# A change to a kernel

A Trainium2 kernel in Tile for eight cores. Each change is traced through the code before it is run; then its result is given, and at the end why.

## The inputs

From the reference program:

~~~python
kernel_name = 'mk_decoder_preln_d1_seqx_r4_385c3f'
~~~

The reference program's inputs, by name, type and shape, before any split over the cores:

~~~text
x: bfloat16 [8, 256, 512]
ctx_2048: bfloat16 [8, 256, 512]
L0_attn_Wq: bfloat16 [512, 512]
L0_attn_bq: bfloat16 [512]
L0_attn_Wk: bfloat16 [512, 512]
L0_attn_bk: bfloat16 [512]
L0_attn_Wv: bfloat16 [512, 512]
L0_attn_bv: bfloat16 [512]
L0_attn_Wo: bfloat16 [512, 512]
L0_attn_bo: bfloat16 [512]
L0_xattn_ssm_kernel: bfloat16 [32, 512]
L0_xattn_D: bfloat16 [32]
L0_ffn_w_router: bfloat16 [8, 512]
L0_ffn_w1: bfloat16 [8, 352, 512]
L0_ffn_w2: bfloat16 [8, 512, 352]
L0_ffn_w3: bfloat16 [8, 352, 512]
~~~

## The kernel

This version passes the check below.

~~~python
import math
import ml_dtypes
import numpy as np
import concourse.bass as bass
from concourse import mybir
from concourse.libnrt import ArmIdentity, PhysicalAddress, get_dma_mask_from_physical
BF = mybir.dt.bfloat16
F32 = mybir.dt.float32
ALU = mybir.AluOpType
ACT = mybir.ActivationFunctionType
AX = mybir.AxisListType
H, D, E = 16, 32, 512
NX, FE = 8, 352
CAP = 64
OFF = [0, 8, 15, 21, 26, 30, 33, 35, 36]
def input_shard_spec():
    batch = (("core_a", "core_b", "hbm"), None, None)
    return {"x": batch, "ctx_2048": batch}
def _slopes():
    start = 2 ** (-(2 ** -(math.log2(H) - 3)))
    return [start * start**i for i in range(H)]
def _aug_rows():
    bf = ml_dtypes.bfloat16
    a = np.zeros((128, 4, 2, 128), np.float32)
    sl = np.asarray(_slopes(), np.float32)
    for g in range(4):
        for c in range(4):
            a[32 * g + c, c] = 1.0
            a[32 * g + 4 + c, c] = 1.0
            rest = (sl[4 * c + g] * np.arange(256, dtype=np.float32)).reshape(2, 128)
            for r in range(3):
                term = rest.astype(bf).astype(np.float32)
                a[32 * g + 8 + r, c] = term
                rest = rest - term
    return a.astype(bf)
def kernel(tc, ins, outs):
    nc = tc.nc
    out = outs[0]
    slopes = _slopes()
    from contextlib import ExitStack
    with ExitStack() as es:
        cst = es.enter_context(tc.tile_pool(name="cst", bufs=1))
        wts = es.enter_context(tc.tile_pool(name="wts", bufs=1))
        big = es.enter_context(tc.tile_pool(name="big", bufs=1))
        wk = es.enter_context(tc.tile_pool(name="wk", bufs=2))
        sm = es.enter_context(tc.tile_pool(name="sm", bufs=4))
        dr = es.enter_context(tc.tile_pool(name="dr", bufs=1, space=bass.MemoryType.DRAM))
        pp = es.enter_context(tc.tile_pool(name="pp", bufs=7, space=bass.MemoryType.PSUM))
        es.enter_context(tc.manual_schedule())
        def ps(shape=(128, 512), dt=F32, tag="ps"):
            return pp.tile(list(shape), dt, tag=tag, name=tag, bufs={"ps": 6, "acc": 2}[tag])
        xin = big.tile([128, 2, E], BF, name="xin", tag="xin")
        nc.sync.dma_start(out=xin[:, 0, :], in_=ins["x"][0, 0:128, :])
        nc.scalar.dma_start(out=xin[:, 1, :], in_=ins["x"][0, 128:256, :])
        wqkvo = {}
        def load_w(n):
            w = wts.tile([128, 4, E], BF, name=n, tag=n)
            nc.sync.dma_start_transpose(out=w[:], in_=ins["L0_attn_" + n][:, :])
            wqkvo[n] = w
        kern = big.tile([32, 640], BF, name="kern")
        dcol = big.tile([32, 1], BF, name="dcol")
        brow = cst.tile([1, 2, E], BF, name="brow")
        bqk8 = cst.tile([8, 128], BF, name="bqk8")
        wrow = cst.tile([8, E], BF, name="wrow")
        aug_d = nc.inline_tensor(_aug_rows(), name="aug_rows")
        aug = cst.tile([128, 4, 2, 128], BF, name="aug")
        load_w("Wq")
        for i, n in enumerate(("bq", "bk")):
            nc.scalar.dma_start(out=bqk8[4 * i : 4 * i + 4, :], in_=ins["L0_attn_" + n][:].rearrange("(c p) -> c p", p=128))
        nc.scalar.dma_start(out=kern[:, 128:640], in_=ins["L0_xattn_ssm_kernel"][:, :])
        nc.scalar.dma_start(out=dcol[:], in_=ins["L0_xattn_D"][:].rearrange("(h o) -> h o", o=1))
        load_w("Wk")
        ctxT = big.tile([128, 4, 256], BF, name="ctxT")
        nc.sync.dma_start_transpose(out=ctxT[:], in_=ins["ctx_2048"][0])
        load_w("Wv")
        for i, n in enumerate(("bv", "bo")):
            nc.sync.dma_start(out=brow[0:1, i, :], in_=ins["L0_attn_" + n][:].rearrange("(o e) -> o e", o=1))
        nc.sync.dma_start(out=aug[:], in_=aug_d[:, :, :, :])
        nc.sync.dma_start(out=wrow[:], in_=ins["L0_ffn_w_router"][:, :])
        dist = cst.tile([128, 384], F32, name="dist")
        nc.gpsimd.iota(dist[:, 0:128], pattern=[[1, 128]], base=0, channel_multiplier=0,
                       allow_small_or_imprecise_dtypes=True)
        nc.gpsimd.iota(dist[:, 128:384], pattern=[[1, 256]], base=0, channel_multiplier=0,
                       allow_small_or_imprecise_dtypes=True)
        nc.gpsimd.affine_select(out=dist[:, 0:128], in_=dist[:, 0:128], pattern=[[-1, 128]], compare_op=ALU.is_ge,
                                fill=-1e30, base=0, channel_multiplier=1)
        nc.gpsimd.affine_select(out=dist[:, 128:384], in_=dist[:, 128:384], pattern=[[-1, 256]], compare_op=ALU.is_ge,
                                fill=-1e30, base=128, channel_multiplier=1)
        ident = cst.tile([128, 128], BF, name="ident")
        nc.gpsimd.memset(ident[:], 1.0)
        nc.gpsimd.affine_select(out=ident[:], in_=ident[:], pattern=[[-1, 128]], compare_op=ALU.is_equal,
                                fill=0.0, base=0, channel_multiplier=1)
        flip = cst.tile([128, 128], BF, name="flip")
        nc.gpsimd.memset(flip[:], 1.0)
        nc.gpsimd.affine_select(out=flip[:], in_=flip[:], pattern=[[1, 128]], compare_op=ALU.is_equal,
                                fill=0.0, base=-127, channel_multiplier=1)
        cmask = cst.tile([128, 1, 128], BF, name="cmask")
        nc.gpsimd.memset(cmask[:], 0.0)
        before = cst.tile([128, 128], BF, name="before")
        slots = cst.tile([128, NX, CAP], BF, name="slots")
        onec = cst.tile([128, 1], BF, name="onec")
        zeros = cst.tile([128, 512], BF, name="zeros")
        nc.vector.memset(zeros[:], 0.0)
        mhalf = cst.tile([128, 1], F32, name="mhalf")
        nc.vector.memset(mhalf[:], -0.5)
        ones = cst.tile([1, 128], BF, name="ones")
        nc.vector.memset(ones[:], 1.0)
        mm = big.tile([128, 2, 4, 32], BF, name="mm")
        nc.vector.memset(mm[:], 0.0)
        nc.vector.memset(mm[:, :, :, 8:11], 1.0)
        nc.vector.memset(kern[:, 0:128], 0.0)
        bias = big.tile([128, H, 384], F32, name="bias", tag="bias")
        def bias_rows(h0, h1):
            for h in range(h0, h1):
                nc.vector.tensor_scalar(bias[:, h, :], dist[:], float(slopes[h]), None, ALU.mult)
        def fill(n):
            p = ps(tag="acc")
            for _ in range(n):
                nc.tensor.matmul(p[:], lhsT=zeros[:, 0:128], rhs=zeros[:], start=True, stop=True)
        class LN:
            def __init__(self, src, name, dst=None):
                self.src = src
                self.st = sm.tile([128, 6], F32, name="st", tag="st")
                self.mv = sm.tile([128, 2], F32, name="mv", tag="mv")
                self.ve = sm.tile([128, 1], F32, name="ve", tag="ve")
                self.rs = sm.tile([128, 1], F32, name="rs", tag="rs")
                self.y = wk.tile([128, E], BF, name=name, tag="lnout", bufs=2)[:] if dst is None else dst
            def stats(self):
                nc.vector.bn_stats(self.st[:], self.src)
                nc.vector.bn_aggr(self.mv[:], self.st[:])
                nc.vector.tensor_scalar(self.ve[:], self.mv[:, 1:2], 1e-5, None, ALU.add)
                nc.gpsimd.tensor_tensor(self.rs[:], self.ve[:], mhalf[:], ALU.pow)
                return self
            def apply(self):
                nc.vector.tensor_scalar(self.y, self.src, self.mv[:, 0:1], self.rs[:], ALU.subtract, ALU.mult)
                return self
            def transposed(self, dst):
                p = ps((128, 4, 128), BF)
                for c in range(4):
                    nc.tensor.transpose(p[:, c, :], self.y[:, c * 128 : (c + 1) * 128], ident[:])
                nc.scalar.copy(dst, p[:])
        xnT = big.tile([128, 4, 256], BF, name="xnT", tag="xnT")
        bias_rows(0, 4)
        fill(9)
        l0 = LN(xin[:, 0, :], "xn")
        l1 = LN(xin[:, 1, :], "xn")
        l0.stats()
        l1.stats()
        l0.apply()
        l1.apply()
        nc.gpsimd.affine_select(out=cmask[:, 0, :], in_=cmask[:, 0, :], pattern=[[1, 128]], compare_op=ALU.is_ge,
                                fill=-1e30, base=0, channel_multiplier=-1)
        va = big.tile([128, 2, H, 33], BF, name="va")
        nc.gpsimd.memset(va[:, :, :, 32:33], 1.0)
        nc.gpsimd.memset(before[:], 1.0)
        nc.gpsimd.affine_select(out=before[:], in_=before[:], pattern=[[1, 128]], compare_op=ALU.is_gt,
                                fill=0.0, base=0, channel_multiplier=-1)
        nc.gpsimd.iota(slots[:], pattern=[[0, NX], [1, CAP]], base=-128, channel_multiplier=0,
                       allow_small_or_imprecise_dtypes=True)
        nc.gpsimd.memset(onec[:], 1.0)
        l0.transposed(xnT[:, :, 0:128])
        l1.transposed(xnT[:, :, 128:256])
        scale = 1.0 / math.sqrt(D)
        bqkT = cst.tile([128, 8], F32, name="bqkT")
        p = ps((128, 8), BF)
        nc.tensor.transpose(p[:], bqk8[:], ident[0:8, 0:8])
        nc.vector.tensor_scalar(bqkT[:, 0:4], p[:, 0:4], scale, None, ALU.mult)
        nc.vector.tensor_copy(bqkT[:, 4:8], p[:, 4:8])
        nc.vector.tensor_add(kern[:, 128:129], kern[:, 128:129], dcol[:])
        kscr = dr.tile([32, 640], BF, name="kscr")
        nc.sync.dma_start(out=kscr[:, :], in_=kern[:])
        xp = big.tile([128, 2, E], BF, name="xp")
        for t in range(2):
            nc.sync.dma_start(out=xp[:, t, :],
                              in_=ins["x"][0, t * 128 : (t + 1) * 128].rearrange("(h j) e -> j h e", j=8))
        load_w("Wo")
        toep = big.tile([128, 16, 576], BF, name="toep", tag="toep")
        for p0 in (0, 8):
            for a in range(2):
                src = kscr[2 * p0 + a : 2 * p0 + a + 1, 1:513]
                src = bass.AP(tensor=src.tensor, offset=src.offset, ap=[[1, 64], [1280, 8], [1, 576]])
                nc.sync.dma_start(out=toep[64 * a : 64 * a + 64, p0 : p0 + 8, :], in_=src)
        wq, wkk, wv, wo = (wqkvo[n] for n in ("Wq", "Wk", "Wv", "Wo"))
        w13, w2c, w2pad = {}, {}, []
        def load_w13(e0):
            if e0 == 6:
                v = big.tile([128, 2, 4, 2 * FE], BF, name="w13_6", tag="toep")[:]
            else:
                v = wts.tile([128, 2, 4, 2 * FE], BF, name=f"w13_{e0}")[:]
            for a, n in enumerate(("L0_ffn_w1", "L0_ffn_w3")):
                nc.sync.dma_start_transpose(out=v[:, a], in_=ins[n][e0 : e0 + 2].rearrange("e f h -> (e f) h"))
            for e in (e0, e0 + 1):
                w13[e] = [v[:, a, :, (e - e0) * FE : (e - e0 + 1) * FE] for a in range(2)]
        def load_w2(e0, n):
            v = wts.tile([128, 3, n, E], BF, name=f"w2_{e0}")[:]
            rows = ins["L0_ffn_w2"][e0 : e0 + n].rearrange("e h f -> (e h) f")
            flat = v.rearrange("p a e f -> p a (e f)")
            nc.sync.dma_start_transpose(out=flat[:, 0:2], in_=rows[:, 0:256])
            nc.sync.dma_start_transpose(out=flat[:, 2:3], in_=rows[:, 224:352])
            for e in range(e0, e0 + n):
                w2c[e] = v[:, :, e - e0, :]
        def zero_pad(e0, n):
            for e in range(e0, e0 + n):
                nc.gpsimd.memset(w2c[e][0:32, 2, :], 0.0)
        load_w13(0)
        load_w2(0, 4)
        load_w13(2)
        load_w13(4)
        load_w2(4, 2)
        bias_rows(4, 16)
        qT = big.tile([128, 4, 256], BF, name="qT")
        kT = big.tile([128, 4, 256], BF, name="kT")
        def project(w, c2):
            p = ps((128, 2, 256))
            for cc in range(2):
                c = 2 * c2 + cc
                for k in range(4):
                    nc.tensor.matmul(p[:, cc, :], lhsT=w[:, k, c * 128 : (c + 1) * 128], rhs=xnT[:, k, :],
                                     start=(k == 0), stop=(k == 3), skip_group_check=True)
            return p
        kT2 = big.tile([128, 8, 8, 16], BF, name="kT2", tag="kT2")
        kv = big.tile([128, 8, 36, 16], BF, name="kv")
        y = big.tile([128, 4, 36, 32], BF, name="y")
        def flips():
            src = ctxT[:].rearrange("p l (h a i) -> p l h a i", a=2, i=8)
            for half in range(2):
                p = ps((128, 4, 16, 8))
                for a in range(2):
                    nc.tensor.matmul(p[64 * a : 64 * a + 64], lhsT=flip[:, 64 - 64 * half : 128 - 64 * half],
                                     rhs=src[:, :, :, a, :], start=True, stop=True, skip_group_check=True)
                for l in range(4):
                    nc.scalar.copy(kT2[:, 2 * l + half].rearrange("p i h -> p h i"), p[:, l])
        for c2 in range(2):
            p = project(wq, c2)
            for cc in range(2):
                c = 2 * c2 + cc
                nc.scalar.activation(qT[:, c, :], p[:, cc, :], ACT.Identity, bias=bqkT[:, c : c + 1], scale=scale)
        for c2 in range(2):
            p = project(wkk, c2)
            nc.vector.tensor_tensor(kT[:, 2 * c2 : 2 * c2 + 2, :], p[:],
                                    bqkT[:, 4 + 2 * c2 : 6 + 2 * c2].rearrange("p (c o) -> p c o", o=1)
                                    .to_broadcast([128, 2, 256]), ALU.add)
            if c2 == 0:
                flips()
        mneg = big.tile([128, 2, 4, 4], F32, name="mneg")
        mT = big.tile([128, 256], BF, name="mT")
        PT = big.tile([128, 3, 4, 4, 128], BF, name="PT", tag="PT")
        x1 = big.tile([128, 2, E], F32, name="x1")
        rm = {}
        def rm_mm(t, c0, g0):
            nk = 128 * (t + 1)
            cs = 4 // (t + 1)
            tiles = {g: ps((128, cs, nk)) for g in (g0, g0 + 1)}
            for cc in range(cs):
                for g in tiles:
                    r = slice(32 * g, 32 * g + 32)
                    nc.tensor.matmul(tiles[g][:, cc, :], lhsT=qT[r, c0 + cc, t * 128 : t * 128 + 128],
                                     rhs=kT[r, c0 + cc, 0:nk], start=True, stop=True, skip_group_check=True)
            rm[t, c0, g0] = tiles
        def rm_dve(t, c0, g0):
            nk = 128 * (t + 1)
            cs = 4 // (t + 1)
            for g, tile_ in rm.pop((t, c0, g0)).items():
                for cc in range(cs):
                    c = c0 + cc
                    h = 4 * c + g
                    junk = wk.tile([128, 256], BF, name="junk")
                    nc.vector.tensor_tensor_reduce(
                        out=junk[:, 0:nk], in0=tile_[:, cc, :],
                        in1=bias[:, h, 0:128] if t == 0 else bias[:, h, 128:384],
                        scale=-1.0, scalar=3.0e38, op0=ALU.add, op1=ALU.min,
                        accum_out=mneg[:, t, g, c : c + 1])
        def max_split(t):
            nc.vector.tensor_copy(mm[:, t, :, 0:4], mneg[:, t])
            nc.vector.tensor_tensor(mm[:, t, :, 4:8], mneg[:, t], mm[:, t, :, 0:4], ALU.subtract)
        def max_rows(t):
            p = ps((128, 128), BF)
            nc.tensor.transpose(p[:], mm[:, t].rearrange("p g r -> p (g r)"), ident[:])
            nc.scalar.copy(mT[:, t * 128 : t * 128 + 128], p[:])
        sc = {}
        def scores(t, kt, g0):
            qs = slice(t * 128, t * 128 + 128)
            tiles = {g: ps((128, 4, 128)) for g in (g0, g0 + 1)}
            if kt == t:
                for g in tiles:
                    nc.tensor.matmul(tiles[g][:], lhsT=ident[:], rhs=cmask[:].to_broadcast([128, 4, 128]),
                                     start=True, stop=False, skip_group_check=True)
            for c in range(4):
                for g in tiles:
                    r = slice(32 * g, 32 * g + 32)
                    nc.tensor.matmul(tiles[g][:, c, :], lhsT=kT[r, c, kt * 128 : kt * 128 + 128],
                                     rhs=qT[r, c, qs], start=(kt != t and c == 0), stop=False, skip_group_check=True)
            sc[t, kt, g0] = tiles
        def expo(t, kt, g0):
            qs = slice(t * 128, t * 128 + 128)
            tiles = sc.pop((t, kt, g0))
            for c in range(4):
                for g in tiles:
                    r = slice(32 * g, 32 * g + 32)
                    nc.tensor.matmul(tiles[g][:, c, :], lhsT=aug[r, c, kt, :],
                                     rhs=mT[r, qs], start=False, stop=True, skip_group_check=True)
            for g in tiles:
                nc.scalar.activation(PT[:, t + kt, g], tiles[g][:], ACT.Exp)
        def v_proj(t):
            p = ps(tag="acc")
            nc.tensor.matmul(p[:], lhsT=ones[:], rhs=brow[0:1, 0, :], start=True, stop=False)
            for k in range(4):
                nc.tensor.matmul(p[:], lhsT=xnT[:, k, t * 128 : (t + 1) * 128], rhs=wv[:, k, :],
                                 start=False, stop=(k == 3))
            nc.scalar.copy(va[:, t, :, 0:32], p[:].rearrange("p (h d) -> p h d", d=32))
        pv, oo = {}, {}
        def pv_mm(t):
            for hb in range(2):
                p = pv[t, hb] = ps((128, 8, 33))
                for hh in range(8):
                    h = 8 * hb + hh
                    c, g = h // 4, h % 4
                    for kt in range(t + 1):
                        nc.tensor.matmul(p[:, hh, :], lhsT=PT[:, t + kt, g, c, :], rhs=va[:, kt, h, :],
                                         start=(kt == 0), stop=(kt == t), skip_group_check=True)
        def pv_norm(t):
            o = oo[t] = wk.tile([128, E], BF, name="o")
            for hb in range(2):
                p = pv.pop((t, hb))
                rc = sm.tile([128, 8, 1], F32, name="rc", tag="rc")
                nc.vector.reciprocal(rc[:], p[:, :, 32:33])
                nc.vector.tensor_tensor(o[:, hb * 256 : (hb + 1) * 256].rearrange("p (h d) -> p h d", d=32),
                                        p[:, :, 0:32], rc[:].to_broadcast([128, 8, 32]), ALU.mult)
        def attn_tr(t):
            o = oo.pop(t)
            pT = ps((128, 4, 128), BF)
            for c in range(4):
                nc.tensor.transpose(pT[:, c, :], o[:, c * 128 : (c + 1) * 128], ident[:])
            oT = oo[t] = wk.tile([128, 4, 128], BF, name="oT")
            nc.scalar.copy(oT[:].rearrange("p c (j h) -> p c h j", j=8), pT[:].rearrange("p c (h j) -> p c h j", j=8))
        wo_ps = {}
        def attn_wo(t):
            oT = oo.pop(t)
            p = wo_ps[t] = ps(tag="acc")
            nc.tensor.matmul(p[:], lhsT=ones[:], rhs=brow[0:1, 1, :], start=True, stop=False)
            for c in range(4):
                nc.tensor.matmul(p[:], lhsT=oT[:, c, :], rhs=wo[:, c, :], start=False, stop=(c == 3))
        def residual(t):
            nc.vector.tensor_tensor(x1[:, t, :], wo_ps.pop(t)[:], xp[:, t, :], ALU.add)
        def pairs(engine, i):
            n = 8 - i
            engine.tensor_tensor(kv[:, :, OFF[i] : OFF[i + 1], :], kT2[:, :, i:8, :],
                                 kT2[:, :, i : i + 1, :].to_broadcast([128, 8, n, 16]), ALU.mult)
        def conv(p0, n):
            tiles = [ps((128, 3, 4, 36)) for _ in range(2)]
            for hh in range(n):
                for d in range(-1, 7):
                    ob0 = (d + 1) // 2
                    for a in range(2):
                        r = slice(64 * a, 64 * a + 64)
                        nc.tensor.matmul(
                            tiles[a][:, hh, ob0:4, :],
                            lhsT=toep[r, p0 + hh, (d + 1) * 64 : (d + 1) * 64 + 128],
                            rhs=kv[r, 2 * ob0 - d : 7 - d : 2, :, p0 + hh],
                            start=(d == -1),
                            stop=(d == 6),
                            skip_group_check=True,
                        )
            for a in range(2):
                dst = y[:].rearrange("p l r (h a) -> p a h l r", a=2)[:, a, p0 : p0 + n]
                nc.scalar.copy(dst, tiles[a][:, 0:n])
        x2 = big.tile([128, 2, E], F32, name="x2")
        xn3T = big.tile([128, 4, 256], BF, name="xn3T", tag="xnT")
        cwB = big.tile([128, 2, NX, 128], BF, name="cwB", tag="kT2")
        wrt = cst.tile([128, 4, NX], BF, name="wrt")
        q2s, pacc = {}, {}
        def router_weights():
            p = ps((128, 4, NX), BF)
            for c in range(4):
                nc.tensor.transpose(p[:, c, :], wrow[:, c * 128 : (c + 1) * 128], ident[0:8, 0:8])
            nc.scalar.copy(wrt[:], p[:])
        def q_t(ln, t):
            q2 = q2s[t] = wk.tile([128, 4, 8, 16], BF, name="q2")
            ln.transposed(q2[:].rearrange("p l i h -> p l (i h)"))
        def gate_alloc(t):
            pacc[t] = ps(tag="acc")
        def gate(t, i):
            P, q2 = Pb[:, t], q2s[t]
            hs = slice(16 * t, 16 * t + 16)
            n = 8 - i
            nc.vector.tensor_tensor(P[:, :, i, i:8, :], y[:, :, OFF[i] : OFF[i + 1], hs],
                                    q2[:, :, i : i + 1, :].to_broadcast([128, 4, n, 16]), ALU.mult)
            if i < 7:
                nc.vector.tensor_tensor(P[:, :, i + 1 : 8, i, :], y[:, :, OFF[i] + 1 : OFF[i + 1], hs],
                                        q2[:, :, i + 1 : 8, :], ALU.mult)
        def gate_sum(t, r):
            for l in range(4):
                nc.tensor.matmul(pacc[t][:, l * 128 : (l + 1) * 128], lhsT=Pb[:, t, l, r].rearrange("p j h -> p (j h)"),
                                 rhs=ident[:], start=(r == 0 and l == 0), stop=(r == 7), skip_group_check=True)
        def gate_add(t):
            nc.vector.tensor_tensor(x2[:, t, :], pacc.pop(t)[:], x1[:, t, :], ALU.add)
        xn3 = big.tile([128, 2, E], BF, name="xn3")
        posm = big.tile([128, 2, NX, 1], BF, name="posm")
        cw = big.tile([128, 2, NX, 1], BF, name="cw")
        sel = big.tile([128, 2, NX], BF, name="sel")
        lg = big.tile([128, 2, NX], F32, name="lg")
        m8 = big.tile([128, 2, 8], F32, name="m8")
        count = big.tile([1, 1], F32, name="count")
        counti = big.tile([1, 1], mybir.dt.int32, name="counti")
        def choose(t):
            pl = ps((128, NX))
            for c in range(4):
                nc.tensor.matmul(pl[:], lhsT=xn3T[:, c, t * 128 : t * 128 + 128], rhs=wrt[:, c, :],
                                 start=(c == 0), stop=(c == 3))
            nc.vector.max(m8[:, t], pl[:])
            nc.vector.tensor_scalar(sel[:, t], pl[:], m8[:, t, 1:2], None, ALU.is_ge)
            nc.vector.tensor_copy(lg[:, t], pl[:])
        def rank(t):
            p = ps((128, NX))
            nc.tensor.matmul(p[:], lhsT=before[:], rhs=sel[:, t], start=True, stop=True)
            nc.vector.scalar_tensor_tensor(posm[:, t, :, 0], sel[:, t], -128.0, p[:], ALU.mult, ALU.add)
        def one_hot(t, base):
            d = wk.tile([128, NX, CAP], BF, name="d")
            key = posm[:, t]
            if base:
                key = sm.tile([128, NX, 1], BF, name="key", tag="key")
                nc.vector.tensor_scalar(key[:], posm[:, t], float(-base), None, ALU.add)
                key = key[:]
            nc.vector.tensor_tensor(d[:], slots[:], key.to_broadcast([128, NX, CAP]), ALU.is_equal)
            return d
        def mix(t):
            df = sm.tile([128, 1], F32, name="df", tag="df")
            nc.vector.tensor_tensor(df[:], m8[:, t, 0:1], m8[:, t, 1:2], ALU.subtract)
            th = sm.tile([128, 1], F32, name="th", tag="th")
            nc.scalar.activation(th[:], df[:], ACT.Tanh, scale=0.5)
            eq = sm.tile([128, NX], F32, name="eq", tag="eq")
            nc.vector.tensor_scalar(eq[:], lg[:, t], m8[:, t, 0:1], None, ALU.is_ge)
            wlo = sm.tile([128, 1], F32, name="wlo", tag="wlo")
            nc.vector.tensor_scalar(wlo[:], th[:], -0.5, 0.5, ALU.mult, ALU.add)
            mk = sm.tile([128, NX], F32, name="mk", tag="mk")
            nc.vector.tensor_scalar(mk[:], sel[:, t], wlo[:], None, ALU.mult)
            nc.vector.scalar_tensor_tensor(cw[:, t, :, 0], eq[:], th[:], mk[:], ALU.mult, ALU.add)
        def gather(t, d, tag):
            xg = wts.tile([128, 4, NX, CAP], BF, name="xg", tag=tag)
            for c in range(4):
                p = ps((128, NX, CAP))
                nc.tensor.matmul(p[:], lhsT=xn3[:, t, c * 128 : (c + 1) * 128], rhs=d[:], start=True, stop=True)
                (nc.vector.tensor_copy if c == 1 or c == 3 * t else nc.scalar.copy)(xg[:, c], p[:])
            return xg
        def back_dve(t, d):
            dw = wk.tile([128, NX, CAP], BF, name="dw", bufs=1)
            nc.vector.tensor_tensor(dw[:], d[:], cw[:, t].to_broadcast([128, NX, CAP]), ALU.mult)
            return dw
        def back_pe(dw):
            p = ps((128, 4, 128), BF)
            for q in range(4):
                nc.tensor.transpose(p[:, q, :], dw[:, 2 * q : 2 * q + 2, :].rearrange("p e s -> p (e s)"), ident[:])
            wt = wk.tile([128, 4, 128], BF, name="wt")
            nc.scalar.copy(wt[:], p[:])
            return wt
        fin = big.tile([128, 2, E], BF, name="fin", tag="xin")
        acc = {}
        def gates_mm(xg, q):
            hh = []
            for a in range(2):
                p = ps((128, 3, 2, CAP))
                for e in range(2):
                    for j, f0 in enumerate((0, 128, 224)):
                        for k in range(4):
                            nc.tensor.matmul(p[:, j, e, :], lhsT=w13[2 * q + e][a][:, k, f0 : f0 + 128],
                                             rhs=xg[:, k, 2 * q + e, :],
                                             start=(k == 0), stop=(k == 3), skip_group_check=True)
                hh.append(p)
            s = wk.tile([128, 3, 2, CAP], BF, name="s")
            nc.scalar.activation(s[:], hh[0][:], ACT.Silu)
            return s, hh[1]
        def gates_dve(sh):
            gw = wk.tile([128, 3, 2, CAP], BF, name="gw", bufs=4)
            nc.vector.tensor_tensor(gw[:], sh[0][:], sh[1][:], ALU.mult)
            return gw
        yb_of = []
        def down(t, q, gw):
            p = ps()
            for j in range(3):
                for e in range(2):
                    nc.tensor.matmul(p[CAP * e : CAP * e + CAP], lhsT=gw[:, j, e, :], rhs=w2c[2 * q + e][:, j, :],
                                     start=(j == 0), stop=(j == 2), skip_group_check=True)
            (nc.scalar.copy if q % 2 == 0 else nc.vector.tensor_copy)(yb_of[0][:, t, q, :], p[:])
        def combine(t, wt, first=True):
            if first:
                acc[t] = ps(tag="acc")
            for q in range(4):
                nc.tensor.matmul(acc[t][:], lhsT=wt[:, q, :], rhs=yb_of[0][:, t, q, :],
                                 start=(first and q == 0), stop=(q == 3), skip_group_check=True)
        def finish(t):
            nc.vector.tensor_tensor(fin[:, t, :], acc[t][:], x2[:, t, :], ALU.add)
        def max_count():
            p = ps((1, 2, NX))
            for t in range(2):
                nc.tensor.matmul(p[:, t, :], lhsT=onec[:], rhs=sel[:, t], start=True, stop=True, skip_group_check=True)
            nc.vector.reduce_max(count[:], p[:].rearrange("p t e -> p (t e)"), axis=AX.X)
            nc.vector.tensor_copy(counti[:], count[:])
        rm_mm(0, 0, 0)
        rm_mm(0, 0, 2)
        rm_dve(0, 0, 0)
        rm_dve(0, 0, 2)
        max_split(0)
        for i in range(2, 8):
            pairs(nc.gpsimd, i)
        v_proj(0)
        scores(0, 0, 0)
        rm_mm(1, 0, 0)
        max_rows(0)
        expo(0, 0, 0)
        scores(0, 0, 2)
        expo(0, 0, 2)
        rm_dve(1, 0, 0)
        pairs(nc.vector, 0)
        pairs(nc.vector, 1)
        rm_mm(1, 0, 2)
        rm_dve(1, 0, 2)
        fill(4)
        pv_mm(0)
        pv_norm(0)
        conv(0, 2)
        attn_tr(0)
        rm_mm(1, 2, 0)
        rm_dve(1, 2, 0)
        attn_wo(0)
        conv(2, 3)
        residual(0)
        a0 = LN(x1[:, 0, :], "qn").stats()
        rm_mm(1, 2, 2)
        conv(5, 3)
        a0.apply()
        rm_dve(1, 2, 2)
        max_split(1)
        q_t(a0, 0)
        v_proj(1)
        Pb = big.tile([128, 2, 4, 8, 8, 16], BF, name="P", tag="bias")
        scores(1, 1, 0)
        max_rows(1)
        expo(1, 1, 0)
        scores(1, 1, 2)
        expo(1, 1, 2)
        scores(1, 0, 0)
        expo(1, 0, 0)
        gate_alloc(0)
        for i in range(8):
            gate(0, i)
            gate_sum(0, i)
        gate_add(0)
        b0 = LN(x2[:, 0, :], "xn3", xn3[:, 0, :]).stats()
        scores(1, 0, 2)
        expo(1, 0, 2)
        pre = cst.tile([1, 1], BF, name="pre")
        nc.scalar.activation(pre[:], PT[0:1, 1, 3, 3, 127:128], ACT.Silu)
        b0.apply()
        pv_mm(1)
        yb_of.append(big.tile([128, 2, 4, E], BF, name="yb", tag="PT"))
        router_weights()
        b0.transposed(xn3T[:, :, 0:128])
        zero_pad(0, 4)
        pv_norm(1)
        conv(8, 3)
        attn_tr(1)
        choose(0)
        attn_wo(1)
        rank(0)
        residual(1)
        a1 = LN(x1[:, 1, :], "qn").stats()
        d0 = one_hot(0, 0)
        a1.apply()
        conv(11, 3)
        q_t(a1, 1)
        conv(14, 2)
        load_w13(6)
        load_w2(6, 2)
        xg0 = gather(0, d0, "Wq")
        gate_alloc(1)
        h00 = gates_mm(xg0, 0)
        for i in range(4):
            gate(1, i)
        g00 = gates_dve(h00)
        h01 = gates_mm(xg0, 1)
        for i in range(4, 8):
            gate(1, i)
        for r in range(8):
            gate_sum(1, r)
        gate_add(1)
        b1 = LN(x2[:, 1, :], "xn3", xn3[:, 1, :]).stats()
        b1.apply()
        g01 = gates_dve(h01)
        zero_pad(4, 2)
        down(0, 0, g00)
        down(0, 1, g01)
        b1.transposed(xn3T[:, :, 128:256])
        h02 = gates_mm(xg0, 2)
        choose(1)
        rank(1)
        d1 = one_hot(1, 0)
        g02 = gates_dve(h02)
        xg1 = gather(1, d1, "Wk")
        mix(0)
        dw0 = back_dve(0, d0)
        down(0, 2, g02)
        mix(1)
        h10 = gates_mm(xg1, 0)
        dw1 = back_dve(1, d1)
        wt0 = back_pe(dw0)
        g10 = gates_dve(h10)
        h11 = gates_mm(xg1, 1)
        down(1, 0, g10)
        wt1 = back_pe(dw1)
        max_count()
        g11 = gates_dve(h11)
        h12 = gates_mm(xg1, 2)
        zero_pad(6, 2)
        down(1, 1, g11)
        g12 = gates_dve(h12)
        h03 = gates_mm(xg0, 3)
        down(1, 2, g12)
        g03 = gates_dve(h03)
        h13 = gates_mm(xg1, 3)
        down(0, 3, g03)
        combine(0, wt0)
        g13 = gates_dve(h13)
        finish(0)
        most = nc.values_load(counti[0:1, 0:1], engines=(mybir.EngineType.PE, mybir.EngineType.DVE,
                                                         mybir.EngineType.Activation), min_val=0, max_val=128)
        down(1, 3, g13)
        combine(1, wt1)
        finish(1)
        with tc.If(most > CAP):
            for t in range(2):
                d = one_hot(t, CAP)
                xg = gather(t, d, "Wv")
                wt = back_pe(back_dve(t, d))
                for q in range(4):
                    down(t, q, gates_dve(gates_mm(xg, q)))
                combine(t, wt, first=False)
                finish(t)
        land = dr.tile([2, 8, 128, E], BF, name="land")
        phys = {ArmIdentity(k, n=128).logical: k for k in range(128)}
        dst_rows = [land[t].rearrange("b (h j) e -> b j h e", j=8) for t in range(2)]
        with tc.collective(replica_groups=[list(range(8))], shared_outs=[land[:]], sems=2) as cc:
            for arm in tc.SwitchCoreId([mybir.EngineType.Pool], n=128):
                me = arm.logical % 8
                root = phys[arm.logical - me]
                if me == 0:
                    cc.wait_entry_barrier(synchronizes=[land[:]])
                    counts = [bin(get_dma_mask_from_physical(phys[arm.logical + r], root)).count("1")
                              for r in range(1, 8)]
                    for t in range(2):
                        cc.wait_inc(cc.sems[t], sum(counts), acquire=[land[t]])
                        nc.gpsimd.dma_start(out=out[1:8, t * 128 : (t + 1) * 128].rearrange("b t e -> b (t e)"),
                                            in_=land[t, 1:8].rearrange("b p e -> b (p e)"))
                else:
                    pa = PhysicalAddress.from_phys(root, node_id=arm.node_id_4)
                    for t in range(2):
                        cc.remote_dma(dst_rows[t][me], fin[:, t, :], remote_sem=cc.sems[t], pid=pa.pnc,
                                      routing_id=pa.rid, dma_engine_mask=get_dma_mask_from_physical(int(arm), root))
        for t in range(2):
            nc.scalar.dma_start(out=out[0, t * 128 : (t + 1) * 128].rearrange("(h j) e -> j h e", j=8),
                                in_=fin[:, t, :])
~~~

## The check

Each version is built for the chip and then run in the instruction-level simulator with its race detector on. The run must end, and the outputs must be finite and agree with the reference within bounds. A version can fail by a data race, a semaphore race, a deadlock, NaN or inf, wrong values, a read of memory that it has not written, or a refusal by the build. The simulator fills memory that was never written with NaN and refuses most reads of bytes that still belong to an earlier tile. Tile gives a tile its slot at its first write; tiles of one tag take their slots in the order in which the code first writes them, while other ready work may be reordered; a deadlock over slots is found when the kernel is built.

## Change 1, to the kernel above

~~~diff
--- before.py
+++ after.py
@@ -158,6 +158,8 @@
         nc.gpsimd.iota(slots[:], pattern=[[0, NX], [1, CAP]], base=-128, channel_multiplier=0,
                        allow_small_or_imprecise_dtypes=True)
         nc.gpsimd.memset(onec[:], 1.0)
+        permute = cst.tile([128, 128], BF, name="permute")
+        nc.gpsimd.tensor_copy(permute[:].rearrange("p (j h) -> p j h", j=8), ident[:].rearrange("p (h j) -> p j h", j=8))
         l0.transposed(xnT[:, :, 0:128])
         l1.transposed(xnT[:, :, 128:256])
         scale = 1.0 / math.sqrt(D)
@@ -169,10 +171,6 @@
         nc.vector.tensor_add(kern[:, 128:129], kern[:, 128:129], dcol[:])
         kscr = dr.tile([32, 640], BF, name="kscr")
         nc.sync.dma_start(out=kscr[:, :], in_=kern[:])
-        xp = big.tile([128, 2, E], BF, name="xp")
-        for t in range(2):
-            nc.sync.dma_start(out=xp[:, t, :],
-                              in_=ins["x"][0, t * 128 : (t + 1) * 128].rearrange("(h j) e -> j h e", j=8))
         load_w("Wo")
         toep = big.tile([128, 16, 576], BF, name="toep", tag="toep")
         for p0 in (0, 8):
@@ -184,7 +182,7 @@
         w13, w2c, w2pad = {}, {}, []
         def load_w13(e0):
             if e0 == 6:
-                v = big.tile([128, 2, 4, 2 * FE], BF, name="w13_6", tag="toep")[:]
+                v = big.tile([128, 2, 4, 2 * FE], BF, name="w13_6")[:]
             else:
                 v = wts.tile([128, 2, 4, 2 * FE], BF, name=f"w13_{e0}")[:]
             for a, n in enumerate(("L0_ffn_w1", "L0_ffn_w3")):
@@ -245,7 +243,6 @@
         mneg = big.tile([128, 2, 4, 4], F32, name="mneg")
         mT = big.tile([128, 256], BF, name="mT")
         PT = big.tile([128, 3, 4, 4, 128], BF, name="PT", tag="PT")
-        x1 = big.tile([128, 2, E], F32, name="x1")
         rm = {}
         def rm_mm(t, c0, g0):
             nk = 128 * (t + 1)
@@ -302,7 +299,7 @@
             for g in tiles:
                 nc.scalar.activation(PT[:, t + kt, g], tiles[g][:], ACT.Exp)
         def v_proj(t):
-            p = ps(tag="acc")
+            p = ps(tag="acc" if t == 0 else "ps")
             nc.tensor.matmul(p[:], lhsT=ones[:], rhs=brow[0:1, 0, :], start=True, stop=False)
             for k in range(4):
                 nc.tensor.matmul(p[:], lhsT=xnT[:, k, t * 128 : (t + 1) * 128], rhs=wv[:, k, :],
@@ -333,15 +330,17 @@
                 nc.tensor.transpose(pT[:, c, :], o[:, c * 128 : (c + 1) * 128], ident[:])
             oT = oo[t] = wk.tile([128, 4, 128], BF, name="oT")
             nc.scalar.copy(oT[:].rearrange("p c (j h) -> p c h j", j=8), pT[:].rearrange("p c (h j) -> p c h j", j=8))
-        wo_ps = {}
+        acc = {}
+        def attn_pre(t):
+            acc[t] = ps(tag="acc")
+            nc.tensor.matmul(acc[t][:], lhsT=permute[:], rhs=xin[:, t, :], start=True, stop=False, skip_group_check=True)
+            nc.tensor.matmul(acc[t][:], lhsT=ones[:], rhs=brow[0:1, 1, :], start=False, stop=False,
+                             skip_group_check=True)
         def attn_wo(t):
             oT = oo.pop(t)
-            p = wo_ps[t] = ps(tag="acc")
-            nc.tensor.matmul(p[:], lhsT=ones[:], rhs=brow[0:1, 1, :], start=True, stop=False)
             for c in range(4):
-                nc.tensor.matmul(p[:], lhsT=oT[:, c, :], rhs=wo[:, c, :], start=False, stop=(c == 3))
-        def residual(t):
-            nc.vector.tensor_tensor(x1[:, t, :], wo_ps.pop(t)[:], xp[:, t, :], ALU.add)
+                nc.tensor.matmul(acc[t][:], lhsT=oT[:, c, :], rhs=wo[:, c, :], start=False, stop=(c == 3),
+                                 skip_group_check=True)
         def pairs(engine, i):
             n = 8 - i
             engine.tensor_tensor(kv[:, :, OFF[i] : OFF[i + 1], :], kT2[:, :, i:8, :],
@@ -364,11 +363,9 @@
             for a in range(2):
                 dst = y[:].rearrange("p l r (h a) -> p a h l r", a=2)[:, a, p0 : p0 + n]
                 nc.scalar.copy(dst, tiles[a][:, 0:n])
-        x2 = big.tile([128, 2, E], F32, name="x2")
         xn3T = big.tile([128, 4, 256], BF, name="xn3T", tag="xnT")
-        cwB = big.tile([128, 2, NX, 128], BF, name="cwB", tag="kT2")
         wrt = cst.tile([128, 4, NX], BF, name="wrt")
-        q2s, pacc = {}, {}
+        q2s = {}
         def router_weights():
             p = ps((128, 4, NX), BF)
             for c in range(4):
@@ -377,8 +374,6 @@
         def q_t(ln, t):
             q2 = q2s[t] = wk.tile([128, 4, 8, 16], BF, name="q2")
             ln.transposed(q2[:].rearrange("p l i h -> p l (i h)"))
-        def gate_alloc(t):
-            pacc[t] = ps(tag="acc")
         def gate(t, i):
             P, q2 = Pb[:, t], q2s[t]
             hs = slice(16 * t, 16 * t + 16)
@@ -390,10 +385,8 @@
                                         q2[:, :, i + 1 : 8, :], ALU.mult)
         def gate_sum(t, r):
             for l in range(4):
-                nc.tensor.matmul(pacc[t][:, l * 128 : (l + 1) * 128], lhsT=Pb[:, t, l, r].rearrange("p j h -> p (j h)"),
-                                 rhs=ident[:], start=(r == 0 and l == 0), stop=(r == 7), skip_group_check=True)
-        def gate_add(t):
-            nc.vector.tensor_tensor(x2[:, t, :], pacc.pop(t)[:], x1[:, t, :], ALU.add)
+                nc.tensor.matmul(acc[t][:, l * 128 : (l + 1) * 128], lhsT=Pb[:, t, l, r].rearrange("p j h -> p (j h)"),
+                                 rhs=ident[:], start=False, stop=(r == 7), skip_group_check=True)
         xn3 = big.tile([128, 2, E], BF, name="xn3")
         posm = big.tile([128, 2, NX, 1], BF, name="posm")
         cw = big.tile([128, 2, NX, 1], BF, name="cw")
@@ -443,7 +436,7 @@
                 (nc.vector.tensor_copy if c == 1 or c == 3 * t else nc.scalar.copy)(xg[:, c], p[:])
             return xg
         def back_dve(t, d):
-            dw = wk.tile([128, NX, CAP], BF, name="dw", bufs=1)
+            dw = wk.tile([128, NX, CAP], BF, name="dw")
             nc.vector.tensor_tensor(dw[:], d[:], cw[:, t].to_broadcast([128, NX, CAP]), ALU.mult)
             return dw
         def back_pe(dw):
@@ -454,47 +447,52 @@
             nc.scalar.copy(wt[:], p[:])
             return wt
         fin = big.tile([128, 2, E], BF, name="fin", tag="xin")
-        acc = {}
         def gates_mm(xg, q):
             hh = []
             for a in range(2):
-                p = ps((128, 3, 2, CAP))
-                for e in range(2):
-                    for j, f0 in enumerate((0, 128, 224)):
-                        for k in range(4):
-                            nc.tensor.matmul(p[:, j, e, :], lhsT=w13[2 * q + e][a][:, k, f0 : f0 + 128],
-                                             rhs=xg[:, k, 2 * q + e, :],
-                                             start=(k == 0), stop=(k == 3), skip_group_check=True)
+                p = ps((128, FE))
+                for k in range(4):
+                    for e in range(2):
+                        nc.tensor.matmul(p[CAP * e : CAP * e + CAP], lhsT=xg[:, k, 2 * q + e, :],
+                                         rhs=w13[2 * q + e][a][:, k, :],
+                                         start=(k == 0), stop=(k == 3), skip_group_check=True)
                 hh.append(p)
-            s = wk.tile([128, 3, 2, CAP], BF, name="s")
+            s = wk.tile([128, FE], BF, name="s")
             nc.scalar.activation(s[:], hh[0][:], ACT.Silu)
             return s, hh[1]
         def gates_dve(sh):
-            gw = wk.tile([128, 3, 2, CAP], BF, name="gw", bufs=4)
+            gw = wk.tile([128, FE], BF, name="gw")
             nc.vector.tensor_tensor(gw[:], sh[0][:], sh[1][:], ALU.mult)
             return gw
+        def hidden_t(gw):
+            p = ps((128, 3, 128), BF)
+            for j, f0 in enumerate((0, 128, 224)):
+                nc.tensor.transpose(p[:, j, :], gw[:, f0 : f0 + 128], ident[:])
+            gT = wk.tile([128, 3, 128], BF, name="gT", bufs=3)
+            nc.vector.tensor_copy(gT[:], p[:])
+            return gT
         yb_of = []
         def down(t, q, gw):
             p = ps()
             for j in range(3):
                 for e in range(2):
-                    nc.tensor.matmul(p[CAP * e : CAP * e + CAP], lhsT=gw[:, j, e, :], rhs=w2c[2 * q + e][:, j, :],
+                    nc.tensor.matmul(p[CAP * e : CAP * e + CAP], lhsT=gw[:, j, CAP * e : CAP * e + CAP], rhs=w2c[2 * q + e][:, j, :],
                                      start=(j == 0), stop=(j == 2), skip_group_check=True)
-            (nc.scalar.copy if q % 2 == 0 else nc.vector.tensor_copy)(yb_of[0][:, t, q, :], p[:])
-        def combine(t, wt, first=True):
-            if first:
-                acc[t] = ps(tag="acc")
+            nc.scalar.copy(yb_of[0][:, t, q, :], p[:])
+        def combine(t, wt):
             for q in range(4):
                 nc.tensor.matmul(acc[t][:], lhsT=wt[:, q, :], rhs=yb_of[0][:, t, q, :],
-                                 start=(first and q == 0), stop=(q == 3), skip_group_check=True)
+                                 start=False, stop=(q == 3), skip_group_check=True)
         def finish(t):
-            nc.vector.tensor_tensor(fin[:, t, :], acc[t][:], x2[:, t, :], ALU.add)
+            nc.vector.tensor_copy(fin[:, t, :], acc[t][:])
         def max_count():
             p = ps((1, 2, NX))
             for t in range(2):
                 nc.tensor.matmul(p[:, t, :], lhsT=onec[:], rhs=sel[:, t], start=True, stop=True, skip_group_check=True)
             nc.vector.reduce_max(count[:], p[:].rearrange("p t e -> p (t e)"), axis=AX.X)
             nc.vector.tensor_copy(counti[:], count[:])
+        load_w13(6)
+        load_w2(6, 2)
         rm_mm(0, 0, 0)
         rm_mm(0, 0, 2)
         rm_dve(0, 0, 0)
@@ -503,127 +501,118 @@
         for i in range(2, 8):
             pairs(nc.gpsimd, i)
         v_proj(0)
+        rm_mm(1, 0, 0)
+        rm_dve(1, 0, 0)
         scores(0, 0, 0)
-        rm_mm(1, 0, 0)
         max_rows(0)
         expo(0, 0, 0)
         scores(0, 0, 2)
         expo(0, 0, 2)
-        rm_dve(1, 0, 0)
+        rm_mm(1, 0, 2)
+        rm_dve(1, 0, 2)
+        attn_pre(0)
+        v_proj(1)
+        rm_mm(1, 2, 0)
+        rm_dve(1, 2, 0)
         pairs(nc.vector, 0)
         pairs(nc.vector, 1)
-        rm_mm(1, 0, 2)
-        rm_dve(1, 0, 2)
-        fill(4)
         pv_mm(0)
         pv_norm(0)
-        conv(0, 2)
+        rm_mm(1, 2, 2)
         attn_tr(0)
-        rm_mm(1, 2, 0)
-        rm_dve(1, 2, 0)
-        attn_wo(0)
-        conv(2, 3)
-        residual(0)
-        a0 = LN(x1[:, 0, :], "qn").stats()
-        rm_mm(1, 2, 2)
-        conv(5, 3)
-        a0.apply()
         rm_dve(1, 2, 2)
         max_split(1)
-        q_t(a0, 0)
-        v_proj(1)
         Pb = big.tile([128, 2, 4, 8, 8, 16], BF, name="P", tag="bias")
+        conv(0, 2)
+        attn_wo(0)
+        a0 = LN(acc[0][:], "qn").stats()
         scores(1, 1, 0)
         max_rows(1)
         expo(1, 1, 0)
         scores(1, 1, 2)
+        a0.apply()
         expo(1, 1, 2)
+        conv(2, 3)
         scores(1, 0, 0)
         expo(1, 0, 0)
-        gate_alloc(0)
-        for i in range(8):
+        q_t(a0, 0)
+        scores(1, 0, 2)
+        expo(1, 0, 2)
+        attn_pre(1)
+        conv(5, 3)
+        pv_mm(1)
+        yb_of.append(big.tile([128, 2, 4, E], BF, name="yb", tag="PT"))
+        pv_norm(1)
+        pre = cst.tile([1, 1], BF, name="pre")
+        nc.scalar.activation(pre[:], PT[0:1, 1, 3, 3, 127:128], ACT.Silu)
+        router_weights()
+        for i in range(4):
             gate(0, i)
             gate_sum(0, i)
-        gate_add(0)
-        b0 = LN(x2[:, 0, :], "xn3", xn3[:, 0, :]).stats()
-        scores(1, 0, 2)
-        expo(1, 0, 2)
-        pre = cst.tile([1, 1], BF, name="pre")
-        nc.scalar.activation(pre[:], PT[0:1, 1, 3, 3, 127:128], ACT.Silu)
+        attn_tr(1)
+        conv(8, 3)
+        for i in range(4, 8):
+            gate(0, i)
+            gate_sum(0, i)
+        b0 = LN(acc[0][:], "xn3", xn3[:, 0, :]).stats()
+        attn_wo(1)
+        a1 = LN(acc[1][:], "qn").stats()
         b0.apply()
-        pv_mm(1)
-        yb_of.append(big.tile([128, 2, 4, E], BF, name="yb", tag="PT"))
-        router_weights()
-        b0.transposed(xn3T[:, :, 0:128])
-        zero_pad(0, 4)
-        pv_norm(1)
-        conv(8, 3)
-        attn_tr(1)
-        choose(0)
-        attn_wo(1)
-        rank(0)
-        residual(1)
-        a1 = LN(x1[:, 1, :], "qn").stats()
-        d0 = one_hot(0, 0)
         a1.apply()
         conv(11, 3)
+        b0.transposed(xn3T[:, :, 0:128])
         q_t(a1, 1)
+        zero_pad(0, 4)
         conv(14, 2)
-        load_w13(6)
-        load_w2(6, 2)
-        xg0 = gather(0, d0, "Wq")
-        gate_alloc(1)
-        h00 = gates_mm(xg0, 0)
+        choose(0)
+        rank(0)
         for i in range(4):
             gate(1, i)
-        g00 = gates_dve(h00)
-        h01 = gates_mm(xg0, 1)
+            gate_sum(1, i)
+        d0 = one_hot(0, 0)
         for i in range(4, 8):
             gate(1, i)
-        for r in range(8):
-            gate_sum(1, r)
-        gate_add(1)
-        b1 = LN(x2[:, 1, :], "xn3", xn3[:, 1, :]).stats()
+            gate_sum(1, i)
+        xg0 = gather(0, d0, "Wq")
+        b1 = LN(acc[1][:], "xn3", xn3[:, 1, :]).stats()
+        h00 = gates_mm(xg0, 0)
         b1.apply()
-        g01 = gates_dve(h01)
-        zero_pad(4, 2)
-        down(0, 0, g00)
-        down(0, 1, g01)
         b1.transposed(xn3T[:, :, 128:256])
-        h02 = gates_mm(xg0, 2)
+        g00 = gates_dve(h00)
+        zero_pad(4, 4)
+        h01 = gates_mm(xg0, 1)
         choose(1)
         rank(1)
         d1 = one_hot(1, 0)
-        g02 = gates_dve(h02)
+        g00 = hidden_t(g00)
+        down(0, 0, g00)
+        g01 = gates_dve(h01)
         xg1 = gather(1, d1, "Wk")
         mix(0)
+        mix(1)
         dw0 = back_dve(0, d0)
-        down(0, 2, g02)
-        mix(1)
-        h10 = gates_mm(xg1, 0)
         dw1 = back_dve(1, d1)
-        wt0 = back_pe(dw0)
-        g10 = gates_dve(h10)
-        h11 = gates_mm(xg1, 1)
-        down(1, 0, g10)
-        wt1 = back_pe(dw1)
         max_count()
-        g11 = gates_dve(h11)
-        h12 = gates_mm(xg1, 2)
-        zero_pad(6, 2)
-        down(1, 1, g11)
-        g12 = gates_dve(h12)
-        h03 = gates_mm(xg0, 3)
-        down(1, 2, g12)
-        g03 = gates_dve(h03)
-        h13 = gates_mm(xg1, 3)
-        down(0, 3, g03)
-        combine(0, wt0)
-        g13 = gates_dve(h13)
-        finish(0)
-        most = nc.values_load(counti[0:1, 0:1], engines=(mybir.EngineType.PE, mybir.EngineType.DVE,
-                                                         mybir.EngineType.Activation), min_val=0, max_val=128)
-        down(1, 3, g13)
+        units = [(0, 1), (1, 0), (1, 1), (0, 2), (1, 2), (0, 3), (1, 3)]
+        xgs = (xg0, xg1)
+        hs = {(0, 1): g01}
+        wt0 = wt1 = None
+        for n, u in enumerate(units):
+            if n + 1 < len(units):
+                nxt = gates_mm(xgs[units[n + 1][0]], units[n + 1][1])
+            g = hidden_t(hs.pop(u))
+            if n + 1 < len(units):
+                hs[units[n + 1]] = gates_dve(nxt)
+            if n == 2:
+                wt0 = back_pe(dw0)
+            if n == 3:
+                wt1 = back_pe(dw1)
+            down(*u, g)
+            if u == (0, 3):
+                combine(0, wt0)
+                finish(0)
+                most = nc.values_load(counti[0:1, 0:1], engines=(mybir.EngineType.PE, mybir.EngineType.DVE,
+                                                                 mybir.EngineType.Activation), min_val=0, max_val=128)
         combine(1, wt1)
         finish(1)
         with tc.If(most > CAP):
@@ -632,8 +621,8 @@
                 xg = gather(t, d, "Wv")
                 wt = back_pe(back_dve(t, d))
                 for q in range(4):
-                    down(t, q, gates_dve(gates_mm(xg, q)))
-                combine(t, wt, first=False)
+                    down(t, q, hidden_t(gates_dve(gates_mm(xg, q))))
+                combine(t, wt)
                 finish(t)
         land = dr.tile([2, 8, 128, E], BF, name="land")
         phys = {ArmIdentity(k, n=128).logical: k for k in range(128)}
~~~

### Trace

1. Hunks in order.
- `permute` is a new [128,128] BF tile in `cst`, written by a Pool copy from `ident`.
- `xp` and its two DMAs go.
- `w13_6` leaves tag "toep" for its own slot in `big`.
- `x1`, `x2`, `cwB`, `pacc`, `gate_alloc`, `gate_add` and `residual` go.
- `v_proj(1)` takes a "ps" bank.
- `attn_pre` opens `acc[t]`. `attn_wo`, `gate_sum` and `combine` add to it, and `finish` copies it out.
- `dw` goes to two slots.
- `gates_mm` swaps its operands, `hidden_t` transposes with `gT` (three slots), and `down` reads `gT`.
- `load_w13(6)` and `load_w2(6, 2)` move up, and the main sequence is reordered. The overflow branch uses `hidden_t`.

2. Is the permutation right? The copy makes column j*16+h of `permute` equal to column h*8+j of `ident`. With `lhsT=permute[:]`, output row j*16+h is xin row h*8+j. The removed load `"(h j) e -> j h e"` put the same row there. Row 0 is token 0, row 17 (j=1, h=1) is token 9, row 127 is token 127. Both views are [128,8,16], both operands are in SBUF, and `ident` is finished earlier on Pool with a tracked dependency. Multiplying bf16 by 1.0 into fp32 is exact.

3. Do the "acc" slots suffice? Two banks exist, six go to "ps", eight in all. First writes in order are `fill(9)`, `v_proj(0)`, `acc[0]`, `acc[1]`. The fill tile ends with its matmuls. The `v_proj(0)` tile ends at the copy into `va`, well before `attn_pre(1)`. `fill(4)` is gone and `v_proj(1)` uses "ps". No fifth tile asks, so the two long-lived tiles block nothing.

4. Do the written-bits carry the running sum? `attn_pre` has `start=True` over all 512 columns and 128 partitions, so every bit of that bank is set. All later writes have `start=False`: bias row, four `wo` matmuls, 32 `gate_sum` matmuls (r=0 to 7, l=0 to 3), four `combine` matmuls, and again in the branch. The Trainium skill's PSUM page says a matmul without the first flag adds where the bit is set and that `last_mm` has no observable effect on hardware, so on a chip the intermediate `stop=True` closes nothing. Each tile has its own bank, so another group's start cannot clear these bits.

5. Could the vector reads of `acc[t]` meet a matmul in the same bank? `a0.stats` and `a0.apply` read `acc[0]` after `attn_wo(0)`. The next writer is `gate_sum(0, 0)`, which also needs `q2` made from `a0.y`. `b0` reads after `gate_sum(0, 7)`, and `combine(0, wt0)` needs values made from `b0.y`. For t=1 the chain is the same: `a1.apply`, then gates, then `b1`, then `combine(1, wt1)`. Tile also serializes two engines on one bank. Each vector instruction has one PSUM tensor input, which is legal.

6. Does interleaving `gate` with `gate_sum` read unfinished rows of `Pb`? Gate i writes row i from column i up, and column i of rows i+1 to 7. Row 0 is complete after gate 0. Row 3 gets columns 0 to 2 from gates 0 to 2 and 3 to 7 from gate 3. Row 7 is complete after gate 7. So `gate_sum(t, i)` follows its last writer. For `y`, t=0 needs pairs 0 to 7, written by `conv(0,2)`, `conv(2,3)`, `conv(5,3)`, all earlier. t=1 needs 8 to 15, written by `conv(8,3)`, `conv(11,3)`, `conv(14,2)`, also earlier.

7. The new expert shapes. `gates_mm` writes [64,352] fp32 at partitions 0 and 64, 1408 bytes of a bank. The k-outer order interleaves two starts in one bank, but the halves lie in different quadrants, and the clear covers only quadrants written. `hidden_t` transposes columns 0, 128 and 224, so block j has f on partitions and e*64+slot on columns. `down` takes `gw[:, j, 64e:64e+64]` against `w2c[..][:, j, :]`. Block 2 repeats f 224 to 255, and `w2c[e][0:32, 2, :]` is zeroed by `zero_pad(0, 4)` before `down(0, 0, ...)` and `zero_pad(4, 4)` before q=2. `s` times the second PSUM tile has one PSUM input.

8. The unit loop. n=0: issue (1,0), transpose (0,1), multiply (1,0), down (0,1). n=3: issue (1,2), transpose (0,2), build `wt1`, down (0,2). n=5: issue (1,3), down (0,3), `combine(0, wt0)` with `wt0` from n=2. n=6: no issue, down (1,3). All eight (t,q) are written, with (0,0) before the loop. Two `gw` slots hold: the third product reuses `g00`'s slot, whose reader `hidden_t` is earlier. "ps" live count is at most two gate tiles plus the transpose and the output, with draining by later-freed engines none.

9. Can "ps" deadlock in the reordered part? Every `rm_mm` pair is drained by `rm_dve` before another pair follows, except pairs (0,0,0) and (0,0,2), four banks. `rm_mm(1,2,2)` holds two across `attn_tr(0)`, whose input `pv_norm(0)` precedes on VectorE. `conv(0,2)`, the `scores` pair and `max_rows(1)` come to five, and their ScalarE drains are in the same order. No drain lies behind an instruction that waits for its bank.

10. Slots in SBUF. `fin` takes `xin`'s slot; the last `xin` read is `attn_pre(1)`, before `finish(0)`. `yb` is created before `pre` reads `PT`, but its first write is `down(0, 0, ...)`, after that read. `Pb` follows the last `rm_dve`. `xg0`, `xg1` and the branch's `xg` follow the last uses of `Wq`, `Wk`, `Wv`. `xn3T` follows `v_proj(1)`.

11. Space in bytes, small tiles rounded to 32: `cst` 10688, `wts` 74752, `big` 104192, `wk` 20480, `sm` 1408. The sum is 211520. The skill's SBUF page gives about 208 KiB, or 212992. The same sum for the old code is 210752: the new `w13_6` (11264) is nearly repaid by `xp`, `x1`, `x2` and `cwB`. It fits with about 1,300 to spare, though the exact reserve of the builder is not printed.

12. Overflow branch: `combine` adds to the already finished sum and `finish` rewrites `fin`. The residual is inside the bank, so it is counted once. Engines used are PE, VectorE and ScalarE, the three that `most` is loaded on.

13. Weighing: no fault was found on any schedule. The riskiest new access is the long-lived `acc[t]`, read by VectorE between matmul runs; the single `start=True` in `attn_pre` and the data chain through `q2` and `xg` close it. What remains is the tight space total. The forecast is a pass.

Verdict before the run: it passes the check (chance of passing: 85 in 100).

### Result

The version passed the check.

## Why change 1 passed

A near version deadlocked:

~~~text
concourse.bass_interp.DeadlockException: Deadlock detected!
Tile dw_1305 (needed by I-1306, InstTensorTensor from kernel.py::440) is waiting for a slot of tag 'dw' (without tag= or offset=, a tile's tag is its name) of pool 'wk' (bufs=1); all of that tag's slots are held by dw_1303.
If the tiles on a line above must be live at the same time, raise bufs= for their tag or give some of them another tag.
Core 0, ins I-1310, InstTensorReduce from kernel.py::492 deadlocked waiting for instruction I-1306, InstTensorTensor from kernel.py::440 to start in instruction I-1310
[cut]
~~~

From that version to this one:

~~~diff
--- before.py
+++ after.py
@@ -437,5 +437,5 @@
             return xg
         def back_dve(t, d):
-            dw = wk.tile([128, NX, CAP], BF, name="dw", bufs=1)
+            dw = wk.tile([128, NX, CAP], BF, name="dw")
             nc.vector.tensor_tensor(dw[:], d[:], cw[:, t].to_broadcast([128, NX, CAP]), ALU.mult)
             return dw
~~~

The place that could most easily break is `dw = wk.tile([128, NX, CAP], BF, name="dw")`. The change now places `dw0 = back_dve(0, d0)` and `dw1 = back_dve(1, d1)` side by side. Their readers, the transposes in `back_pe`, come only at `if n == 2:` and `if n == 3:` in the unit loop. Both tiles are therefore live at once, and pool `wk` with `bufs=2` gives each its own slot.

With `bufs=1`, `dw_1305` waits for `dw_1303`, as the message says. `dw_1303` is freed only by the transposes of `back_pe(dw0)`. On TensorE these stand behind `hidden_t` transposes that need `gates_dve` products, and on VectorE those products stand behind the blocked multiply I-1306. The message shows that queue: I-1310, a reduce that is likely `reduce_max` in `max_count`, waits for I-1306 to start. The release chain through TensorE is read from the code; the printed part of the message does not show it.

The kernel before the change had `bufs=1` and passed: there `wt0 = back_pe(dw0)` needed no VectorE work queued behind `dw1`. The deciding rule, a slot wait until the earlier tile is released, comes from the message.

On a chip. No chip run of this version is shown, and a pass in the simulator leaves that open.

The trace in hindsight. The forecast was right, but no step traced the deciding place: step 1 only notes "`dw` goes to two slots", and step 8 follows `gw` and `wt` without asking when `dw0` is released.

Step 8 is false in "at most two gate tiles plus the transpose and the output": at n=2 and n=3 `back_pe` takes another "ps" tile, so by the step's own sum the count is five, still within six.

Step 9 is false in "in the same order": ScalarE copies the `max_rows(1)` tile out before it drains the `scores` pair, because the Exp of that pair waits for matmuls that read `mT`. The five banks fit in six either way, so its conclusion stands.

Step 11 is false in "nearly repaid": `xp`, `x1`, `x2` and the `cwB` excess give 2048+4096+4096+2048 = 12288, more than 11264. The growth of 768 is 256 in `cst` plus 1536 in `wk`, less 1024 in `big`. Its totals 211520 and 210752 recount correctly, and the pass settles its doubt about the builder's reserve.

To carry over. When a reorder moves two writes of one tag ahead of the first tile's readers, count the live tiles against `bufs`, and check whether those readers wait on work queued behind the second write.
